# A change to a kernel

A Trainium2 kernel in raw Bass. Each change is traced through the code before it is run; then its result is given, and at the end why.

## The kernel

This version passes the check below. Parts that the changes do not touch are left out, as marked.

~~~python
import math
import concourse.bass as bass
from concourse import mybir
from contextlib import ExitStack
FP32 = mybir.dt.float32
BF16 = mybir.dt.bfloat16
I32 = mybir.dt.int32
ALU = mybir.AluOpType
ACT = mybir.ActivationFunctionType
AX = mybir.AxisListType
P = 128
class Signal:
    def __init__(self, sem, per_layer, before=0):
        self.sem, self.per_layer, self.before = sem, per_layer, before
    def at(self, layer, k):
        return layer * self.per_layer + (self.before + k)
class Chain:
    def __init__(self, eng, sem):
        self.eng, self.sem, self.n = eng, sem, 0
    def step(self, ins):
        ins.then_inc(self.sem, 1)
        self.n += 1
    def wait(self):
        self.eng.wait_ge(self.sem, self.n)
    def restart(self):
        if self.n:
            self.wait()
            self.eng.sem_clear(self.sem)
            self.n = 0
def slot_plan(n_nodes, n_edges, n_tiles):
    mean = (n_edges - n_nodes) / n_nodes
    tail, law, beyond = 1.0, math.exp(-mean), []
    for k in range(4 * int(mean) + 64):
        tail -= law
        beyond.append(n_nodes * max(tail, 0.0))
        law *= mean / (k + 1)
    plan = []
    for t in range(n_tiles):
        most = 0.05 if t == 0 else P * t
        plan.append(next(k for k, b in enumerate(beyond) if b <= most))
    return [max(k, 8) for k in plan[::-1]]
def build(nc, x, src, dst, w_p, b_p, w_q, w_h, w_u, w_mix, v_cols, out):
    N, D = x.shape
    L = w_mix.shape[0]
    E = src.shape[0]
    T = -(-N // P)
    NP = T * P
    LAST = N - (T - 1) * P
    PADS = NP - N
    EP, EC = 125, E // 125
    HC = 25
    HCH = EC // HC
    PLAN = slot_plan(N, E, T)
    KW = PLAN[T - 1]
    LENT = PLAN[0]
    PLAN[T - 1] = KW - LENT
    assert PADS and PLAN[T - 1] > 0
    STRIDE = 8
    WL = KW + STRIDE
    NW = -(-(E // STRIDE + 1) // 16) * 16
    RW = D + KW + 4
    NODE, DEG, ARCS, START = (KW + i for i in range(4))
    BATCHES = [(0, 7), (7, 13), (13, 19), (19, T)]
    SP_LEN = STRIDE * (NW - 1) + WL
    BINS = 64
    BB = BINS // 4
    GW = 4
    GROUPS = []
    for t in range(T):
        full, rest = divmod(PLAN[t], GW)
        k0 = 0
        sizes = [GW] + [rest] * (rest > 0) + [GW] * (full - 1)
        if t == T - 1:
            full, rest = divmod(PLAN[t] - 1, GW)
            sizes = [GW] + [rest] * (rest > 0) + [GW] * (full - 1) + [1]
        for j, nk in enumerate(sizes):
            GROUPS.append((t, j, k0, nk))
            k0 += nk
    NG = len(GROUPS)
    R = 16
    W = 2 * D + 1
    slot_before, slot_total = [], [0] * R
    for n, (_, _, _, nk) in enumerate(GROUPS):
        slot_total[n % R] += 16 * nk
        slot_before.append(slot_total[n % R])
    tile_groups = [[n for n, g in enumerate(GROUPS) if g[0] == t] for t in range(T)]
    END = {tile_groups[t][-1]: t for t in range(T)}
    CLOSE = {tile_groups[t][-1 - (t == T - 1)]: t for t in range(T)}
    CH = [(c, min(4, T - c)) for c in range(0, T, 4)]
    NC = len(CH)
    INV_N = 1.0 / N
    BN_EPS, LN_EPS, STD_EPS, SLOPE, DELTA = 1e-5, 1e-5, 1e-30, 0.01, 4.0
    ctx = ExitStack()
    with ctx:
        def sb(name, shape, dt=FP32):
            return ctx.enter_context(nc.sbuf_tensor(name, shape, dt))
        def sem(name):
            return ctx.enter_context(nc.semaphore(name))
        src_pad = nc.dram_tensor("src_pad", [SP_LEN], I32).ap()
        windows = nc.dram_tensor("windows", [NW, WL], I32).ap()
        rank_dram = nc.dram_tensor("rows_by_rank", [NP, RW], FP32).ap()
        p0_table = nc.dram_tensor("p_by_node", [NP, W], FP32).ap()
        p_table = nc.dram_tensor("p_by_rank", [NP, 2 * D], FP32).ap()
        wide = sb("wide_ident", [P, LAST + P])
        ident, shift = wide[:, LAST:], wide[:, 0:P]
        ones_d = sb("ones_d", [P, P])
        centre = sb("centre", [P, P])
        node_no = sb("node_no", [P, T], I32)
        plan_sb = sb("plan_sb", [P, T])
# ... lines 110 to 141 left out
        G = sb("G", [P, R, GW, W])
        G_flat = G[:, :, :, :].rearrange("p r k f -> p (r k f)")
        def carver(flat, size):
            taken = [0]
            def carve(n):
                at = taken[0]
                taken[0] += n
                assert taken[0] <= size
                return flat[:, at:at + n]
            return carve
        carve = carver(base_flat, 5 * T * D)
        place = carve(2 * BINS * T).rearrange("p (a f) -> p a f", a=2)
# ... lines 154 to 161 left out
        before_b = carve(P // 2).bitcast(BF16)
        carve = carver(G_flat, R * GW * W)
        hot_lo = carve(P * HC)[0:EP, :].bitcast(BF16).rearrange("p (b j c) -> p b j c", b=2, c=HC)
        hot_hi = carve(T * HC)[0:EP, :].bitcast(BF16).rearrange("p (b j c) -> p b j c", b=2, c=HC)
        dst_i = carve(EC)[0:EP, :].bitcast(I32)
        digit_i = carve(2 * EC)[0:EP, :].bitcast(I32).rearrange("p (b c) -> p b c", b=2)
        digit_b = carve(EC)[0:EP, :].bitcast(BF16).rearrange("p (b c) -> p b c", b=2)
        carve = carver(G_flat, R * GW * W)
        p_nat = carve(T * W).rearrange("p (t f) -> p t f", f=W)
        rows_flat = carve(T * RW)
        rows = rows_flat.rearrange("p (t f) -> p t f", f=RW)
        rows_i = rows_flat.bitcast(I32).rearrange("p (t f) -> p t f", f=RW)
        carve = carver(G_flat, R * GW * W)
        cb = carve(3 * 2 * 4 * D).rearrange("p (k b f) -> p k b f", k=3, b=2)
        o_sb = carve(2 * 4 * D).rearrange("p (b f) -> p b f", b=2)
# ... lines 177 to 200 left out
        ex_rank = sb("ex_rank", [P, 1], I32)
        acc = sb("acc", [P, 2, GW, D])
        msq = sb("msq", [P, 2, D])
        var = sb("var", [P, 2, D])
# ... lines 205 to 212 left out
        ps = ctx.enter_context(nc.psum_tensor("ps", [P, 8, 512], FP32))
# ... lines 214 to 228 left out
        s_row = sem("window_rows_known")
        s_wing = [sem(f"windows_gathered{b}") for b in range(len(BATCHES))]
        s_ready = sem("rows_ready")
        s_rowd = sem("rows_scattered")
# ... lines 233 to 246 left out
        w_turned = Signal(sem("own_weights_product"), 1)
        w_ready = Signal(sem("own_weights_ready"), 1)
        p_shift = Signal(sem("p_weight_sums"), 1)
        base_ready = Signal(sem("bases_ready"), NC)
        extras_done = Signal(sem("extras_done"), 1)
        s_dch = sem("dve_step")
        s_turn = sem("pool_turns")
        s_gT = sem("arc_counts_turned")
        s_most = sem("extra_counts_known")
        s_mostT = sem("extra_counts_turned")
        s_extra = sem("extra_counts_ready")
        x_arc = sem("extra_arcs_named")
        x_src = sem("extra_sources_gathered")
        x_node = sem("extra_nodes_named")
        x_p = sem("extra_rows_gathered")
        x_rank = sem("extra_ranks_known")
        x_q = sem("extra_rows_by_rank_gathered")
        s_xch = sem("dve_extra_step")
        gathered = [Signal(sem(f"gathered{i}"), slot_total[i]) for i in range(R)]
        dve_used = Signal(sem("groups_compared"), NG)
        rank_kept = Signal(sem("ranks_kept"), NG)
        pe_used = Signal(sem("groups_summed"), NG)
        lent_sums = Signal(sem("lent_sums_copied"), 1)
        lent_extremes = Signal(sem("lent_extremes_copied"), 1)
        lent_moved = Signal(sem("lent_rows_moved"), 1)
        mean_sq = Signal(sem("squared_means"), T)
        low_ready = Signal(sem("extremes_ready"), T)
        var_ready = Signal(sem("variance_ready"), T)
        std_ready = Signal(sem("deviation_ready"), T)
        agg_turned = Signal(sem("aggregates_turned"), T)
        agg_copied = Signal(sem("aggregates_copied"), T)
        z_done = Signal(sem("update_products"), T)
        z_copied = Signal(sem("update_first_part"), T)
        u_ready = Signal(sem("update_ready"), T)
        u_turned = Signal(sem("update_turned"), T)
        u_copied = Signal(sem("update_copied"), T)
        bn_scaled = Signal(sem("mix_weights_scaled"), 1)
        bn_ready = Signal(sem("bn_folded"), 1)
        bn_var = Signal(sem("bn_variance"), 1)
        s_bnlog = sem("bn_log")
        bn_sd = Signal(sem("bn_inverse_deviation"), 1)
        bias_ps = Signal(sem("mix_bias_product"), 1)
        bias_ready = Signal(sem("mix_bias_ready"), 1)
# ... lines 290 to 314 left out
        def rows_out(c):
            return 16 * sum(CH[i][1] for i in range(c % 2, c + 1, 2))
        block = ctx.enter_context(nc.Block())
        def hot(t):
            return slice(t * P, (t + 1) * P)
        def cols(c):
            t0, nt = CH[c]
            return slice(t0 * P, (t0 + nt) * P)
        def over_bins(ap):
            return ap.rearrange("p (q f) -> p q f", q=4)
        @block.sync
        def _(sp):
# ... lines 327 to 340 left out
            sp.wait_ge(s_info, 1)
            for c, (t0, nt) in enumerate(CH):
                sp.wait_ge(s_p0, c + 1)
                sp.dma_start(p0_table[t0 * P:(t0 + nt) * P, :].rearrange("(t p) f -> p t f", p=P),
# ... lines 345 to 352 left out
            def of_layer(w, l):
                return w[l]
            def update_weights(l):
                sp.dma_start(w_u_sb[:, :, :], of_layer(w_u, l)).then_inc(s_wu, 16)
                sp.dma_start(w_q_sb[:, :], of_layer(w_q, l)).then_inc(s_wu, 16)
                sp.dma_start(w_h_sb[:, :], of_layer(w_h, l)).then_inc(s_wu, 16)
            def mix_weights(l):
                sp.dma_start(w_mix_sb[:, :], of_layer(w_mix, l)).then_inc(s_wa, 16)
                sp.dma_start(v_sb[:, :], of_layer(v_cols, l)).then_inc(s_wa, 16)
            update_weights(0)
            mix_weights(0)
            for l in range(L - 1):
# ... lines 365 to 368 left out
                update_weights(l + 1)
                for c, (t0, nt) in enumerate(CH):
                    sp.wait_ge(p_copied.sem, p_copied.at(l, c + 1))
                    sp.dma_start(p_table[t0 * P:(t0 + nt) * P, :].rearrange("(t p) f -> p t f", p=P),
# ... lines 373 to 377 left out
        def _(pool):
# ... lines 379 to 413 left out
            for b, (t0, t1) in enumerate(BATCHES):
                for t in range(t0, t1):
                    g.indirect_dma_start(win_i[:, t, :], None, windows,
                                         bass.IndirectOffsetOnAxis(ap=row_i[:, t:t + 1], axis=0),
                                         bounds_check=NW - 1, oob_is_err=False).then_inc(s_wing[b], 16)
            pool.wait_ge(s_info, 1)
            pool.wait_ge(s_xn, 32)
            for b, (t0, t1) in enumerate(BATCHES):
                pool.wait_ge(s_ready, b + 1)
                pool.sem_inc(s_turn, 1)
                for t in range(t0, t1):
                    g.indirect_dma_start(rank_dram, bass.IndirectOffsetOnAxis(ap=rank_i[:, t:t + 1], axis=0),
                                         rows[:, t, :], None, bounds_check=NP - 1,
                                         oob_is_err=False).then_inc(s_rowd, 16)
            def extras(l):
                with pool.If(pool.value_load(extra_i[0:1, T:T + 1], min_val=0, max_val=T * E) > 0):
                    with pool.Fori(0, T) as t:
                        more = pool.value_load(extra_i[0:1, bass.ds(t, 1)], min_val=0, max_val=T * E)
                        with pool.If(more > 0):
                            with pool.Fori(0, more):
                                pool.wait_ge(x_arc, 1)
                                pool.sem_clear(x_arc)
                                g.indirect_dma_start(ex_src[:, :], None,
                                                     src_pad.rearrange("(e a) -> e a", a=1),
                                                     bass.IndirectOffsetOnAxis(ap=ex_arc[:, :], axis=0))\
                                    .then_inc(x_src, 16)
                                pool.wait_ge(x_node, 1)
                                pool.sem_clear(x_node)
                                g.indirect_dma_start(ex_row[:, :], None, p0_table,
                                                     bass.IndirectOffsetOnAxis(ap=ex_node[:, :], axis=0))\
                                    .then_inc(x_p, 16)
                                if l:
                                    pool.wait_ge(x_rank, 1)
                                    pool.sem_clear(x_rank)
                                    g.indirect_dma_start(ex_row[:, 0:2 * D], None, p_table,
                                                         bass.IndirectOffsetOnAxis(ap=ex_rank[:, :], axis=0))\
                                        .then_inc(x_q, 16)
                        pool.nop()
                    pool.nop()
                pool.nop()
            def gather(l):
                for n, (t, _, k0, nk) in enumerate(GROUPS):
# ... lines 456 to 460 left out
                    if n >= R:
                        pool.wait_ge(dve_used.sem, dve_used.at(l, n - R + 1))
                        pool.wait_ge(pe_used.sem, pe_used.at(l, n - R + 1))
                        if l == 0:
# ... lines 465 to 476 left out
            for t in range(T):
                pool.wait_ge(f_done, t + 1)
                g.indirect_dma_start(out, bass.IndirectOffsetOnAxis(ap=index[:, t, NODE:NODE + 1], axis=0),
                                     o_sb[:, (t // 4) % 2, (t % 4) * D:(t % 4 + 1) * D], None,
                                     bounds_check=N - 1, oob_is_err=False).then_inc(f_out[(t // 4) % 2], 16)
            for c in (NC - 2, NC - 1):
                pool.wait_ge(f_out[c % 2], rows_out(c))
        @block.tensor
        def _(pe):
            mm = nc.tensor.matmul
            cnt = ps[:, 0, 0:T]
            def count(b, first, last):
                for c in range(HC):
                    ins = mm(cnt, hot_lo[:, b, :, c], hot_hi[:, b, :, c],
                             start=first and c == 0, stop=last and c == HC - 1)
                return ins
            pe.wait_ge(s_digits, 1)
            count(0, True, False).then_inc(s_hist, 1)
            with pe.Fori(0, (HCH - 1) // 2 - 1) as i:
                pe.wait_ge(s_digits, 2 * i + 2)
                count(1, False, False).then_inc(s_hist, 1)
                pe.wait_ge(s_digits, 2 * i + 3)
                count(0, False, False).then_inc(s_hist, 1)
            pe.wait_ge(s_digits, HCH - 1)
            count(1, False, False).then_inc(s_hist, 1)
            pe.wait_ge(s_digits, HCH)
            count(0, False, True).then_inc(s_hist, 1)
            pe.wait_ge(s_const, 4)
            pe.wait_ge(s_deg, 1)
# ... lines 506 to 516 left out
            for s in range(NC + 1):
# ... lines 518 to 525 left out
                if c >= 0:
# ... lines 527 to 530 left out
                    mm(ps[:, 2 + c % 2, 0:nt * D].rearrange("p (t d) -> p t d", d=D), ones_f[0:1, :],
                       b_p_sb[0:1, :].rearrange("p (t d) -> p t d", t=1).to_broadcast([1, nt, D]),
                       start=True, stop=False)
                    for i in range(nt):
                        ins = mm(ps[:, 2 + c % 2, i * D:(i + 1) * D], uT[:, hot(t0 + i)], w_p_sb[:, :],
                                 start=False, stop=i == nt - 1)
                    ins.then_inc(s_np, 1)
            pe.wait_ge(s_idx, 1)
# ... lines 539 to 541 left out
            def project(l, c):
                t0, nt = CH[c]
                if c == 0:
                    pe.wait_ge(s_wc, 32 * (l + 2))
                pe.wait_ge(h_ready.sem, h_ready.at(l, c + 1))
                if c >= 2:
                    pe.wait_ge(p_added.sem, p_added.at(l, c - 1))
                for i in range(nt):
                    ins = mm(ps[:, 4 + c % 2, i * D:(i + 1) * D], hT[:, hot(t0 + i)], w_p_sb[:, :],
                             start=True, stop=True)
                ins.then_inc(p_ps.sem, 1)
# ... lines 553 to 564 left out
            def own_weights(l):
                pe.wait_ge(w_summed.sem, w_summed.at(l, 1))
                mm(ps[:, 7, 0:3 * D], w_q_sb[:, :], w_sum[:, :], start=True, stop=True).then_inc(w_turned.sem, 1)
            def weight_sums(l):
                pe.wait_ge(s_wc, 32 * (l + 2))
                mm(ps[:, 6, 0:D], ones_d[:, :], w_p_sb[:, :], start=True, stop=True).then_inc(p_shift.sem, 1)
            def sums(l, n):
                t, j, _, nk = GROUPS[n]
                out_ps = ps[:, t % 2, 0:2 * D]
                if j == 0:
                    if t == 0:
                        pe.wait_ge(extras_done.sem, extras_done.at(l, 1))
                    if t % 4 == 0:
                        pe.wait_ge(base_ready.sem, base_ready.at(l, t // 4 + 1))
                    if t >= 2:
                        pe.wait_ge(var_ready.sem, var_ready.at(l, t - 1))
                    mm(out_ps, ident[:, :], base[:, t, S1:S2 + 1, :].rearrange("p a d -> p (a d)"),
                       start=True, stop=False)
                    if t == T - 1:
                        pe.wait_ge(lent_sums.sem, lent_sums.at(l, 1))
                        mm(out_ps, shift[0:PADS, :], base[0:PADS, 0, S1:S2 + 1, :].rearrange("p a d -> p (a d)"),
                           start=False, stop=False)
                        pe.wait_ge(lent_extremes.sem, lent_extremes.at(l, 1))
                        for i, own in ((2, TOP), (3, LOW)):
                            mm(ps[:, 6, i * D:(i + 1) * D], shift[0:PADS, :], base[0:PADS, 0, own, :],
                               start=True, stop=False)
                            ins = mm(ps[:, 6, i * D:(i + 1) * D], ident[0:LAST, :], base[0:LAST, t, own, :],
                                     start=False, stop=True)
                        ins.then_inc(lent_moved.sem, 1)
                pe.wait_ge(gathered[n % R].sem, gathered[n % R].at(l, slot_before[n]))
                for k in range(nk):
                    ins = mm(out_ps, ident[:, :], G[:, n % R, k, 0:2 * D],
                             start=False, stop=n in END and k == nk - 1)
                ins.then_inc(pe_used.sem, 1)
            def turn(l, t):
                pe.wait_ge(std_ready.sem, std_ready.at(l, t + 1))
                pe.wait_ge(low_ready.sem, low_ready.at(l, t + 1))
                if t >= 2:
                    pe.wait_ge(agg_copied.sem, agg_copied.at(l, t - 1))
                for i in range(4):
                    ins = nc.tensor.transpose(ps[:, 2 + t % 2, i * D:(i + 1) * D],
                                              agg[:, t % 2, i * D:(i + 1) * D], ident[:, :])
                ins.then_inc(agg_turned.sem, 1)
            def update(l, t):
                z = ps[:, 4 + t % 2, 0:3 * D]
                if t == 0:
                    pe.wait_ge(w_ready.sem, w_ready.at(l, 1))
                if t >= 2:
                    pe.wait_ge(u_ready.sem, u_ready.at(l, t - 1))
                mm(z, hT[:, hot(t)], w_own[:, :], start=True, stop=False)
                pe.wait_ge(agg_copied.sem, agg_copied.at(l, t + 1))
                for i in range(4):
                    ins = mm(z, aggT[:, t % 2, i * D:(i + 1) * D], w_u_sb[:, i, :], start=False, stop=i == 3)
                ins.then_inc(z_done.sem, 1)
            def turn_update(l, t):
                pe.wait_ge(u_ready.sem, u_ready.at(l, t + 1))
                if t >= 1:
                    pe.wait_ge(u_copied.sem, u_copied.at(l, t))
                nc.tensor.transpose(ps[:, 7, 0:D], u_sb[:, t % 2, :], ident[:, :]).then_inc(u_turned.sem, 1)
            def stage_a(l):
                own_weights(l)
                for n in range(NG + 5):
                    if n < NG:
                        sums(l, n)
                    if n == 1 and l < L - 1:
                        weight_sums(l)
                    if n - 4 in END:
                        turn_update(l, END[n - 4])
                    if n - 2 in END:
                        update(l, END[n - 2])
                    if n - 1 in END:
                        turn(l, END[n - 1])
            def mix(l, c):
                w = CH[c][1] * D
                if c >= 1:
                    pe.wait_ge(biased.sem, biased.at(l, c))
                mm(ps[:, 0, 0:w], w_mix_bn[:, :], uT[:, cols(c)], start=True, stop=True).then_inc(mixed.sem, 1)
            def variances(l, c):
                w = CH[c][1] * D
                pe.wait_ge(csq.sem, csq.at(l, c + 1))
                if c >= 1:
                    pe.wait_ge(ln_log.sem, ln_log.at(l, c))
                mm(ps[:, 1, 0:w], ones_d[:, :], cb[:, 1, c % 2, 0:w], start=True, stop=True).then_inc(var_ps.sem, 1)
            def centre_rows(l, c):
                w = CH[c][1] * D
                if c >= 2:
                    pe.wait_ge(normed.sem, normed.at(l, c - 1))
                mm(ps[:, 2 + c % 2, 0:w], centre[:, :], hT[:, cols(c)], start=True, stop=False)
                pe.wait_ge(leaked.sem, leaked.at(l, c + 1))
                mm(ps[:, 2 + c % 2, 0:w], centre[:, :], cb[:, 0, c % 2, 0:w], start=False,
                   stop=True).then_inc(centred.sem, 1)
            def add_input(l, c):
                t0, nt = CH[c]
                y = ps[:, 6 + c % 2, 0:nt * D]
                if c == 0:
                    pe.wait_ge(bias_ready.sem, bias_ready.at(l, 1))
                if c >= 2:
                    pe.wait_ge(f_done, CH[c - 1][0])
                mm(y, ident[:, :], x_r[:, t0:t0 + nt, :].rearrange("p t d -> p (t d)"), start=True, stop=False)
                pe.wait_ge(h_ready.sem, h_ready.at(l, c + 1))
                for i in range(nt):
                    ins = mm(y[:, i * D:(i + 1) * D], hT[:, hot(t0 + i)], ident[:, :], start=False, stop=i == nt - 1)
                ins.then_inc(f_turned, 1)
            def stage_b(l, next_layer):
                pe.wait_ge(bn_scaled.sem, bn_scaled.at(l, 1))
                for s in range(NC + 2):
# ... lines 671 to 677 left out
                    if s < NC:
                        centre_rows(l, s)
                    if s >= 2 and next_layer:
                        project(l, s - 2)
                    if s >= 2 and not next_layer:
                        add_input(l, s - 2)
            for l in range(L):
# ... lines 685 to 687 left out
        def _(act):
# ... lines 689 to 700 left out
            def project(l, c):
                t0, nt = CH[c]
                act.wait_ge(p_added.sem, p_added.at(l, c + 1))
                f(base[:, t0:t0 + nt, SQR, :], base[:, t0:t0 + nt, TOP, :], ACT.Square).then_inc(p_copied.sem, 1)
# ... lines 705 to 713 left out
            def bases(l):
                act.wait_ge(p_copied.sem, p_copied.at(l, 0))
                for c, (t0, nt) in enumerate(CH):
                    if l:
                        f(hT[:, cols(c)], hT[:, cols(c)], ACT.Identity, bias=neg_one[:, 0:1])
                    f(base[:, t0:t0 + nt, LOW, :], base[:, t0:t0 + nt, TOP, :], ACT.Copy)
                    for t in range(t0, t0 + nt):
                        ins = f(base[:, t, S1:S2 + 1, :], base[:, t, TOP:SQR + 1, :], ACT.Copy,
                                scale=self_w[:, t:t + 1])
                    ins.then_inc(base_ready.sem, 1)
            def keep_ranks(l, n):
                t, _, k0, nk = GROUPS[n]
                act.wait_ge(gathered[n % R].sem, gathered[n % R].at(l, slot_before[n]))
                f(index[:, t, k0:k0 + nk], G[:, n % R, 0:nk, 2 * D], ACT.Copy).then_inc(rank_kept.sem, 1)
            def square_mean(l, t):
                act.wait_ge(pe_used.sem, pe_used.at(l, tile_groups[t][-1] + 1))
                if t >= 2:
                    act.wait_ge(var_ready.sem, var_ready.at(l, t - 1))
                if t == 0:
                    f(base[0:PADS, 0, S1:S2 + 1, :], ps[0:PADS, 0, 0:2 * D].rearrange("p (a d) -> p a d", d=D),
                      ACT.Copy).then_inc(lent_sums.sem, 1)
                f(msq[:, t % 2, :], ps[:, t % 2, 0:D], ACT.Square, scale=rdeg[:, t:t + 1]).then_inc(mean_sq.sem, 1)
            def deviation(l, t):
                act.wait_ge(var_ready.sem, var_ready.at(l, t + 1))
                f(agg[:, t % 2, 2 * D:3 * D], agg[:, t % 2, 3 * D:4 * D], ACT.Sqrt,
                  bias=eps_std[:, 0:1]).then_inc(std_ready.sem, 1)
            def copy_turned(l, t):
                act.wait_ge(agg_turned.sem, agg_turned.at(l, t + 1))
                if t >= 2:
                    act.wait_ge(z_done.sem, z_done.at(l, t - 1))
                f(aggT[:, t % 2, :], ps[:, 2 + t % 2, :], ACT.Copy).then_inc(agg_copied.sem, 1)
            def copy_product(l, t):
                act.wait_ge(z_done.sem, z_done.at(l, t + 1))
                if t >= 2:
                    act.wait_ge(u_turned.sem, u_turned.at(l, t - 1))
                f(u_sb[:, t % 2, :], ps[:, 4 + t % 2, 0:D], ACT.Copy).then_inc(z_copied.sem, 1)
            def copy_update(l, t):
                if t == 0:
                    act.wait_ge(s_wa, 32 * (l + 1))
                act.wait_ge(u_turned.sem, u_turned.at(l, t + 1))
                f(uT[:, hot(t)], ps[:, 7, 0:D], ACT.Identity, bias=v_sb[:, 5:6]).then_inc(u_copied.sem, 1)
            def stage_a(l):
                bases(l)
                for n in range(NG + 5):
                    if n - 4 in END:
                        copy_update(l, END[n - 4])
                    if n - 2 in END:
                        copy_product(l, END[n - 2])
                    if n - 1 in END:
                        deviation(l, END[n - 1])
                        copy_turned(l, END[n - 1])
                    if l == 0 and n < NG:
                        keep_ranks(l, n)
                    if n in END:
                        square_mean(l, END[n])
            def add_bias(l, c):
                w = CH[c][1] * D
                act.wait_ge(mixed.sem, mixed.at(l, c + 1))
                if c >= 2:
                    act.wait_ge(centred.sem, centred.at(l, c - 1))
                f(cb[:, 0, c % 2, 0:w], ps[:, 0, 0:w], ACT.Identity, bias=mix_bias[:, 0:1]).then_inc(biased.sem, 1)
            def square_centred(l, c):
                w = CH[c][1] * D
                act.wait_ge(centred.sem, centred.at(l, c + 1))
                if c >= 2:
                    act.wait_ge(normed.sem, normed.at(l, c - 1))
                f(cb[:, 1, c % 2, 0:w], ps[:, 2 + c % 2, 0:w], ACT.Square).then_inc(csq.sem, 1)
            def inverse_deviation(l, c):
                w = CH[c][1] * D
                act.wait_ge(var_ps.sem, var_ps.at(l, c + 1))
                f(cb[:, 1, c % 2, 0:w], ps[:, 1, 0:w], ACT.Ln, bias=eps_ln[:, 0:1]).then_inc(ln_log.sem, 1)
                act.wait_ge(ln_log.sem, ln_log.at(l, c + 1))
                f(cb[:, 1, c % 2, 0:w], cb[:, 1, c % 2, 0:w], ACT.Exp, scale=-0.5).then_inc(ln_sd.sem, 1)
            def exponential(l, c):
                w = CH[c][1] * D
                act.wait_ge(negpart.sem, negpart.at(l, c + 1))
                f(cb[:, 2, c % 2, 0:w], cb[:, 2, c % 2, 0:w], ACT.Exp).then_inc(expd.sem, 1)
            def final_deviation(c):
                nt = CH[c][1]
                act.wait_ge(f_var, c + 1)
                f(fsd[:, 0, c % 2, 0:nt], fmv[:, c % 2, 0:nt, 1], ACT.Ln, bias=eps_ln[:, 0:1]).then_inc(f_log, 1)
                act.wait_ge(f_log, c + 1)
                f(fsd[:, 0, c % 2, 0:nt], fsd[:, 0, c % 2, 0:nt], ACT.Exp, scale=-0.5).then_inc(f_sd, 1)
            def final_norm(c):
                act.wait_ge(f_shift, c + 1)
                if c >= 2:
                    act.wait_ge(f_out[c % 2], rows_out(c - 2))
                for i in range(CH[c][1]):
                    f(o_sb[:, c % 2, i * D:(i + 1) * D], ps[:, 6 + c % 2, i * D:(i + 1) * D], ACT.Identity,
                      scale=fsd[:, 0, c % 2, i:i + 1], bias=fsd[:, 1, c % 2, i:i + 1]).then_inc(f_done, 1)
            def stage_b(l, next_layer):
# ... lines 805 to 810 left out
                for s in range(NC + 3):
                    if 0 <= s - 2 < NC:
                        exponential(l, s - 2)
                    if s < NC:
                        add_bias(l, s)
                    if s >= 3 and next_layer:
                        project(l, s - 3)
                    if s >= 3 and not next_layer:
                        final_deviation(s - 3)
                    if 0 <= s - 1 < NC:
                        inverse_deviation(l, s - 1)
                    if s >= 3 and not next_layer:
                        final_norm(s - 3)
                    if s < NC:
# ... lines 825 to 829 left out
        def _(dve):
            v = nc.vector
            ch = Chain(dve, s_dch)
            TT, TS, STT = v.tensor_tensor, v.tensor_scalar, v.scalar_tensor_tensor
# ... lines 834 to 841 left out
            def hots(b, at):
                lo = digit_b[:, 0:1, bass.ds(at, HC)]
                hi = digit_b[:, 1:2, bass.ds(at, HC)]
                TT(hot_lo[:, b, :, :], digits[0:EP, :, :], lo.to_broadcast([EP, P, HC]), ALU.is_equal)
                TT(hot_hi[:, b, :, :], digits[0:EP, 0:T, :], hi.to_broadcast([EP, T, HC]),
                   ALU.is_equal).then_inc(s_digits, 1)
# ... lines 848 to 858 left out
            dve.wait_ge(s_deg, 1)
            ch.step(STT(key_b[:, :], deg[:, :], float(BINS - 2), real[:, :], ALU.min, ALU.add))
            ch.wait()
            dve.wait_ge(s_pre, 1)
            ch.step(v.memset(small[:, 1, :], 1.0))
            ch.step(v.memset(place[:, 1, :], 1.0))
            ch.wait()
            ch.step(v.tensor_tensor_scan(small[:, 2, :], small[:, 1, :], ps[:, 1, 32:32 + T], 0.0, ALU.mult, ALU.add))
            ch.wait()
            ch.step(TT(small[:, 3, :], small[:, 2, :], ps[:, 1, 32:32 + T], ALU.subtract))
            ch.wait()
            ch.step(TT(start[:, :], small[:, 3, :], ps[:, 1, 0:T], ALU.add))
            ch.wait()
            ch.step(v.tensor_copy(start_i[:, :], start[:, :]))
# ... lines 873 to 902 left out
            def win(i, t0, t1, w, o=0):
                return win_f[:, i, :].rearrange("p (t k) -> p t k", k=WL)[:, t0:t1, o:o + w]
            def per_node(ap, t0, t1, w):
                return ap[:, t0:t1].rearrange("p (t a) -> p t a", a=1).to_broadcast([P, t1 - t0, w])
            ch.step(TS(small[:, 1, :], deg[:, :], -1.0, None, ALU.add))
            for b, (t0, t1) in enumerate(BATCHES):
                dve.wait_ge(s_wing[b], 16 * (t1 - t0))
                ch.step(v.tensor_copy(win(0, t0, t1, WL), win_i[:, t0:t1, :]))
                w = WL
                for i, by in enumerate((4, 2, 1)):
                    w -= by
                    ch.wait()
# ... lines 915 to 917 left out
                    ch.wait()
                    ch.step(TT(win(0, t0, t1, w), win(0, t0, t1, w), win(1, t0, t1, w), ALU.add))
                ch.wait()
                wk = win(1, t0, t1, KW)
# ... lines 922 to 927 left out
                ch.wait()
                ch.step(v.tensor_reduce(small[:, 2, t0:t1], wk, AX.X, ALU.add))
                ch.wait()
                ch.step(TT(arcs_nat[:, t0:t1], deg[:, t0:t1], small[:, 2, t0:t1], ALU.subtract))
# ... lines 932 to 937 left out
                ch.wait()
                ch.step(TT(rows_i[:, t0:t1, D:D + KW], wk, per_node(node_nat, t0, t1, KW), ALU.add))
                ch.wait()
                dve.sem_inc(s_ready, 1)
# ... lines 942 to 946 left out
            dve.wait_ge(s_rows, 1)
            ch.step(TS(small[:, 0, :], deg_r[:, :], 1.0, None, ALU.add))
            ch.wait()
            ch.step(v.reciprocal(rdeg[:, :], small[:, 0, :]))
# ... lines 951 to 961 left out
            ch.wait()
            ch.step(v.tensor_reduce(extra_f[:, T:T + 1], extra_f[:, 0:T], AX.X, ALU.add))
            ch.step(v.tensor_tensor_scan(extra_f[:, T + 1:], small[0:1, 1, :], extra_f[:, 0:T], 0.0,
                                         ALU.mult, ALU.add))
            ch.wait()
            ch.step(TT(extra_f[:, T + 1:], extra_f[:, T + 1:], extra_f[:, 0:T], ALU.subtract))
# ... lines 968 to 970 left out
            def project(l, c):
                t0, nt = CH[c]
                if c == 0:
                    dve.wait_ge(s_wc, 32 * (l + 2))
                dve.wait_ge(p_ps.sem, p_ps.at(l, c + 1))
                TT(base[:, t0:t0 + nt, TOP, :], ps[:, 4 + c % 2, 0:nt * D].rearrange("p (t d) -> p t d", d=D),
                   (b_p_low if l >= 0 else b_p_sb)[:, :].rearrange("p (t d) -> p t d", t=1).to_broadcast([P, nt, D]),
                   ALU.add).then_inc(p_added.sem, 1)
            for c in range(NC):
                project(-1, c)
# ... lines 981 to 985 left out
            def compare(l, n):
                t, j, _, nk = GROUPS[n]
                own = tile_groups[t]
                rest = GROUPS[own[1]][3] < GW
                dve.wait_ge(gathered[n % R].sem, gathered[n % R].at(l, slot_before[n]))
                if j <= rest:
                    return
                here = G[:, n % R, :, 0:D]
                if j == 1 + rest:
                    first, odd = G[:, own[0] % R, :, 0:D], own[1]
                    for i, op in ((0, ALU.max), (1, ALU.min)):
                        ins = TT(acc[:, i, :, :], first, here, op)
                        if rest:
                            ch.step(ins)
                    if rest:
                        ch.wait()
                        w = GROUPS[odd][3]
                        for i, op in ((0, ALU.max), (1, ALU.min)):
                            ins = TT(acc[:, i, 0:w, :], acc[:, i, 0:w, :], G[:, odd % R, 0:w, 0:D], op)
                    ins.then_inc(dve_used.sem, 2 + rest)
                    if t == T - 1:
                        dve.wait_ge(dve_used.sem, dve_used.at(l, n + 1))
                        dve.wait_ge(lent_moved.sem, lent_moved.at(l, 1))
                        for i, op in ((0, ALU.max), (1, ALU.min)):
                            ch.step(TT(acc[:, i, 0, :], acc[:, i, 0, :], ps[:, 6, (2 + i) * D:(3 + i) * D], op))
                        ch.wait()
                    return
                dve.wait_ge(dve_used.sem, dve_used.at(l, n))
                if n not in CLOSE and n in END:
                    TT(acc[:, 0, 0, :], acc[:, 0, 0, :], here[:, 0, :], ALU.max)
                    TT(acc[:, 1, 0, :], acc[:, 1, 0, :], here[:, 0, :], ALU.min).then_inc(dve_used.sem, 1)
                    return
                TT(acc[:, 0, :, :], acc[:, 0, :, :], here, ALU.max)
                TT(acc[:, 1, :, :], acc[:, 1, :, :], here, ALU.min).then_inc(dve_used.sem, 1)
            def own_weights(l):
                dve.wait_ge(s_wu, 48 * (l + 1))
                TT(w_sum[:, :], w_u_sb[:, 0, :], w_u_sb[:, 1, :], ALU.add).then_inc(w_summed.sem, 1)
                dve.wait_ge(w_turned.sem, w_turned.at(l, 1))
                v.tensor_copy(w_own[:, D:3 * D], ps[:, 7, D:3 * D])
                TT(w_own[:, 0:D], ps[:, 7, 0:D], w_h_sb[:, :], ALU.add).then_inc(w_ready.sem, 1)
            def extras(l):
                xc = Chain(dve, s_xch)
                valid, pos, new = ex_f[:, 0:1], ex_f[:, 1:2], ex_f[:, 2:3]
                def of_tile(ap, t):
                    return ap[:, bass.ds(t, 1)]
                def of_base(i, k, t):
                    return base[:, bass.ds(t, 1), i:i + k, :].rearrange("p a k d -> p (a k d)")
                got, used = ex_row[:, 0:2 * D], ex_p[:, 0:2 * D]
                total = dve.value_load(extra_i[0:1, T:T + 1], min_val=0, max_val=T * E)
                with dve.If(total > 0):
                    dve.wait_ge(base_ready.sem, base_ready.at(l, NC))
                    with dve.Fori(0, T) as t:
                        more = dve.value_load(extra_i[0:1, bass.ds(t, 1)], min_val=0, max_val=T * E)
                        ahead = dve.value_load(extra_i[0:1, bass.ds(t + (T + 1), 1)], min_val=0, max_val=T * E)
                        done = dve.snap(l * total + ahead) if l else ahead
                        done_by_rank = dve.snap((l - 1) * total + ahead) if l > 1 else ahead
                        xc.step(v.tensor_copy(ex_k[:, :], of_tile(plan_sb, t)))
                        xc.restart()
                        with dve.If(more > 0):
                            with dve.Fori(0, more) as j:
                                xc.step(TT(valid, ex_k[:, :], of_tile(g_r, t), ALU.is_lt))
                                xc.step(TT(pos, ex_k[:, :], of_tile(start_r, t), ALU.add))
                                xc.wait()
                                xc.step(TT(ex_arc[:, :], pos, valid, ALU.mult))
                                xc.wait()
                                dve.sem_inc(x_arc, 1)
                                dve.wait_ge(x_src, 16 * (done + j) + 16)
                                xc.step(TT(new, ex_src[:, :], of_tile(node_f, t), ALU.subtract))
                                xc.wait()
                                xc.step(TT(new, new, valid, ALU.mult))
                                xc.wait()
                                xc.step(TT(ex_node[:, :], new, of_tile(node_f, t), ALU.add))
                                xc.step(TS(ex_k[:, :], ex_k[:, :], 1.0, None, ALU.add))
                                xc.wait()
                                dve.sem_inc(x_node, 1)
                                dve.wait_ge(x_p, 16 * (done + j) + 16)
                                if l:
                                    xc.step(v.tensor_copy(ex_rank[:, :], ex_row[:, 2 * D:W]))
                                    xc.wait()
                                    dve.sem_inc(x_rank, 1)
                                    dve.wait_ge(x_q, 16 * (done_by_rank + j) + 16)
                                xc.step(TT(of_base(TOP, 1, t), of_base(TOP, 1, t), got[:, 0:D], ALU.max))
                                xc.step(TT(of_base(LOW, 1, t), of_base(LOW, 1, t), got[:, 0:D], ALU.min))
                                xc.step(TS(used, got, valid, None, ALU.mult))
                                xc.wait()
                                xc.step(TT(of_base(S1, 2, t), of_base(S1, 2, t), used, ALU.add))
                                xc.restart()
                        dve.nop()
                    dve.nop()
                dve.nop()
            def close(l, n):
                dve.wait_ge(dve_used.sem, dve_used.at(l, n + 1))
                both = ((0, ALU.max), (1, ALU.min))
                for i, op in both:
                    ch.step(TT(acc[:, i, 0:2, :], acc[:, i, 0:2, :], acc[:, i, 2:4, :], op))
                ch.wait()
                for i, op in both:
                    ch.step(TT(acc[:, i, 0, :], acc[:, i, 0, :], acc[:, i, 1, :], op))
                ch.wait()
            def extremes(l, t):
                dve.wait_ge(dve_used.sem, dve_used.at(l, tile_groups[t][-1] + 1))
                dve.wait_ge(base_ready.sem, base_ready.at(l, t // 4 + 1))
                if t >= 2:
                    dve.wait_ge(agg_turned.sem, agg_turned.at(l, t - 1))
                ch.step(TT(agg[:, t % 2, 0:D], acc[:, 0, 0, :], base[:, t, TOP, :], ALU.max))
                TT(agg[:, t % 2, D:2 * D], acc[:, 1, 0, :], base[:, t, LOW, :], ALU.min).then_inc(low_ready.sem, 1)
                if t == 0:
                    dve.wait_ge(low_ready.sem, low_ready.at(l, 1))
                    v.tensor_copy(base[0:PADS, 0, TOP, :], acc[0:PADS, 0, 0, :])
                    v.tensor_copy(base[0:PADS, 0, LOW, :], acc[0:PADS, 1, 0, :]).then_inc(lent_extremes.sem, 1)
            def variance(l, t):
                dve.wait_ge(mean_sq.sem, mean_sq.at(l, t + 1))
                ch.step(STT(var[:, t % 2, :], ps[:, t % 2, D:2 * D], rdeg[:, t:t + 1], msq[:, t % 2, :],
                            ALU.mult, ALU.subtract))
                ch.wait()
                TS(agg[:, t % 2, 3 * D:4 * D], var[:, t % 2, :], 0.0, None, ALU.max).then_inc(var_ready.sem, 1)
            def combine(l, t):
                U, z = u_sb[:, t % 2, :], ps[:, 4 + t % 2, :]
                dve.wait_ge(z_copied.sem, z_copied.at(l, t + 1))
                ch.step(STT(U, z[:, D:2 * D], amp[:, t:t + 1], U, ALU.mult, ALU.add))
                ch.wait()
                STT(U, z[:, 2 * D:3 * D], att[:, t:t + 1], U, ALU.mult, ALU.add).then_inc(u_ready.sem, 1)
            def statistics(l, t):
                dve.wait_ge(u_copied.sem, u_copied.at(l, t + 1))
                n = PADS if t == 0 else 0
                ch.step(v.bn_stats(bstats[:, t, :], uT[:, t * P + n:(t + 1) * P]))
            def stage_a(l):
                own_weights(l)
                if l:
                    dve.wait_ge(p_stored.sem, p_stored.at(l - 1, 16 * NC))
                dve.sem_inc(s_dturn, 1)
                extras(l)
                dve.sem_inc(extras_done.sem, 1)
                for n in range(NG + 7):
                    if n - 6 in END:
                        statistics(l, END[n - 6])
                    if n - 4 in END:
                        combine(l, END[n - 4])
                    if n - 1 in END:
                        variance(l, END[n - 1])
                    if n == 2 and l < L - 1:
                        dve.wait_ge(p_shift.sem, p_shift.at(l, 1))
                        ch.step(STT(b_p_low[:, :], ps[:, 6, 0:D], -float(D), b_p_sb[:, :], ALU.mult, ALU.add))
                    if n < NG:
                        compare(l, n)
                        if n in CLOSE:
                            close(l, n)
                        if n in END:
                            extremes(l, END[n])
                ch.wait()
                v.bn_aggr(mv[:, 0:2], bstats[:, :, :].rearrange("p t s -> p (t s)")).then_inc(bn_var.sem, 1)
                dve.wait_ge(s_wa, 32 * (l + 1))
                ch.step(TS(beta_up[:, :], v_sb[:, 4:5], 1.0, None, ALU.add))
                dve.wait_ge(bn_sd.sem, bn_sd.at(l, 1))
                TS(w_mix_bn[:, :], w_mix_sb[:, :], v_sb[:, 0:1], mv[:, 5:6], ALU.mult, ALU.mult)\
                    .then_inc(bn_scaled.sem, 1)
                ch.step(STT(mv[:, 7:8], mv[:, 5:6], mv[:, 0:1], v_sb[:, 0:1], ALU.mult, ALU.mult))
                ch.wait()
                TT(mv[:, 6:7], v_sb[:, 1:2], mv[:, 7:8], ALU.subtract).then_inc(bn_ready.sem, 1)
                dve.wait_ge(bias_ps.sem, bias_ps.at(l, 1))
                TT(mix_bias[:, :], ps[:, 7, 0:1], v_sb[:, 2:3], ALU.add).then_inc(bias_ready.sem, 1)
            def leak(l, c):
                t_c = cb[:, 0, c % 2, 0:CH[c][1] * D]
                dve.wait_ge(biased.sem, biased.at(l, c + 1))
                STT(t_c, t_c, SLOPE, t_c, ALU.mult, ALU.max).then_inc(leaked.sem, 1)
            def norm(l, c):
                w = CH[c][1] * D
                dve.wait_ge(ln_sd.sem, ln_sd.at(l, c + 1))
                STT(hT[:, cols(c)], ps[:, 2 + c % 2, 0:w], v_sb[:, 3:4], cb[:, 1, c % 2, 0:w],
                    ALU.mult, ALU.mult).then_inc(normed.sem, 1)
                dve.wait_ge(normed.sem, normed.at(l, c + 1))
                TS(cb[:, 2, c % 2, 0:w], hT[:, cols(c)], v_sb[:, 4:5], 0.0, ALU.add, ALU.min)\
                    .then_inc(negpart.sem, 1)
            def elu_plus_one(l, c):
                w = CH[c][1] * D
                dve.wait_ge(expd.sem, expd.at(l, c + 1))
                STT(hT[:, cols(c)], hT[:, cols(c)], beta_up[:, 0:1], cb[:, 2, c % 2, 0:w], ALU.add, ALU.max)\
                    .then_inc(h_ready.sem, 1)
            def final_statistics(c):
                nt = CH[c][1]
                dve.wait_ge(f_turned, c + 1)
                for i in range(nt):
                    ch.step(v.bn_stats(fstats[:, i, :], ps[:, 6 + c % 2, i * D:(i + 1) * D]))
                ch.wait()
                for i in range(nt):
                    ch.step(v.bn_aggr(fmv[:, c % 2, i, :], fstats[:, i, :]))
                ch.wait()
                dve.sem_inc(f_var, 1)
            def final_shift(c):
                nt = CH[c][1]
                dve.wait_ge(f_sd, c + 1)
                STT(fsd[:, 1, c % 2, 0:nt], fmv[:, c % 2, 0:nt, 0], -1.0, fsd[:, 0, c % 2, 0:nt],
                    ALU.mult, ALU.mult).then_inc(f_shift, 1)
            def stage_b(l, next_layer):
                for s in range(NC + 3):
                    if s >= 3 and next_layer:
                        project(l, s - 3)
                    if s >= 3 and not next_layer:
                        final_statistics(s - 3)
                    if 0 <= s - 2 < NC:
                        elu_plus_one(l, s - 2)
                    if s < NC:
                        leak(l, s)
                    if s >= 3 and not next_layer:
                        final_shift(s - 3)
                    if 0 <= s - 1 < NC:
# ... lines 1192 to 1196 left out
def kernel(x, src, dst, L0_gnn_Mw, L0_gnn_Mb, L0_gnn_Uw, L0_gnn_Ub, L0_gnn_bn_g, L0_gnn_bn_b,
# ... lines 1198 to 1202 left out
    L, D = Mw.shape[0], Mw.shape[1]
# ... lines 1204 to 1210 left out
    arrays = {k: np.ascontiguousarray(a) for k, a in arrays.items()}
    nc = bacc.Bacc("TRN2", target_bir_lowering=False, num_devices=1)
    args = [nc.dram_tensor(f"in_{k}", a.shape, mybir.dt.from_np(a.dtype), kind="ExternalInput").ap()
            for k, a in arrays.items()]
    out = nc.dram_tensor("out_h", arrays["x"].shape, FP32, kind="ExternalOutput").ap()
    build(nc, *args, out)
    r = run_bass_kernel_spmd(nc, [{f"in_{k}": a for k, a in arrays.items()}], core_ids=[0])
    return r.results[0]["out_h"]
~~~

## The check

Each version is built for the chip and then run in the instruction-level simulator with its race detector on. The run must end, and the outputs must be finite and agree with the reference within bounds. A version can fail by a data race, a semaphore race, a deadlock, NaN or inf, wrong values, a read of memory that it has not written, or a refusal by the build. The simulator fills memory that was never written with NaN and refuses most reads of bytes that still belong to an earlier tile.

## Change 1, to the kernel above

~~~diff
--- before.py
+++ after.py
@@ -85,6 +85,7 @@
         slot_before.append(slot_total[n % R])
     tile_groups = [[n for n, g in enumerate(GROUPS) if g[0] == t] for t in range(T)]
     END = {tile_groups[t][-1]: t for t in range(T)}
+    FOLD = {n: i for i, n in enumerate(n for n in range(NG) if GROUPS[n][3] > 2)}
     CLOSE = {tile_groups[t][-1 - (t == T - 1)]: t for t in range(T)}
     CH = [(c, min(4, T - c)) for c in range(0, T, 4)]
     NC = len(CH)
@@ -265,6 +266,7 @@
         gathered = [Signal(sem(f"gathered{i}"), slot_total[i]) for i in range(R)]
         dve_used = Signal(sem("groups_compared"), NG)
         rank_kept = Signal(sem("ranks_kept"), NG)
+        folded = Signal(sem("groups_folded"), len(FOLD))
         pe_used = Signal(sem("groups_summed"), NG)
         lent_sums = Signal(sem("lent_sums_copied"), 1)
         lent_extremes = Signal(sem("lent_extremes_copied"), 1)
@@ -591,10 +593,13 @@
                             ins = mm(ps[:, 6, i * D:(i + 1) * D], ident[0:LAST, :], base[0:LAST, t, own, :],
                                      start=False, stop=True)
                         ins.then_inc(lent_moved.sem, 1)
+                if n in FOLD:
+                    pe.wait_ge(folded.sem, folded.at(l, FOLD[n] + 1))
                 pe.wait_ge(gathered[n % R].sem, gathered[n % R].at(l, slot_before[n]))
-                for k in range(nk):
+                left = min(nk, 2)
+                for k in range(left):
                     ins = mm(out_ps, ident[:, :], G[:, n % R, k, 0:2 * D],
-                             start=False, stop=n in END and k == nk - 1)
+                             start=False, stop=n in END and k == left - 1)
                 ins.then_inc(pe_used.sem, 1)
             def turn(l, t):
                 pe.wait_ge(std_ready.sem, std_ready.at(l, t + 1))
@@ -1017,6 +1022,18 @@
                     return
                 TT(acc[:, 0, :, :], acc[:, 0, :, :], here, ALU.max)
                 TT(acc[:, 1, :, :], acc[:, 1, :, :], here, ALU.min).then_inc(dve_used.sem, 1)
+            def fold(l, n):
+                t, j, _, nk = GROUPS[n]
+                own = tile_groups[t]
+                rest = GROUPS[own[1]][3] < GW
+                if j <= rest or n not in FOLD:
+                    return
+                dve.wait_ge(dve_used.sem, dve_used.at(l, n + 1))
+                for g in own[0:j + 1] if j == 1 + rest else [n]:
+                    if g in FOLD:
+                        more = GROUPS[g][3] - 2
+                        TT(G[:, g % R, 0:more, 0:2 * D], G[:, g % R, 0:more, 0:2 * D],
+                           G[:, g % R, 2:2 + more, 0:2 * D], ALU.add).then_inc(folded.sem, 1)
             def own_weights(l):
                 dve.wait_ge(s_wu, 48 * (l + 1))
                 TT(w_sum[:, :], w_u_sb[:, 0, :], w_u_sb[:, 1, :], ALU.add).then_inc(w_summed.sem, 1)
@@ -1128,6 +1145,7 @@
                         ch.step(STT(b_p_low[:, :], ps[:, 6, 0:D], -float(D), b_p_sb[:, :], ALU.mult, ALU.add))
                     if n < NG:
                         compare(l, n)
+                        fold(l, n)
                         if n in CLOSE:
                             close(l, n)
                         if n in END:
~~~

### Trace

**Step 1. The hunks.**
- Hunk 1 adds `FOLD`, a numbering of the groups whose size `nk` is 3 or 4.
- Hunk 2 adds one semaphore, `groups_folded`, raised `len(FOLD)` times per layer.
- Hunk 3, PE `sums`: a wait on `folded` before the group's matmuls, and only slots 0 and 1 of the group are summed. It touches G and PSUM bank `t % 2`.
- Hunk 4, DVE `fold(l, n)`: slots 2.. of a group are added into slots 0.. in place, over columns 0:2D of G, raising `folded`.
- Hunk 5 calls `fold` after `compare` in the DVE loop of `stage_a`.

**Step 2. Does the arithmetic keep the sum?** For nk = 4, `more` = 2: slots 0,1 += slots 2,3, and PE sums slots 0,1. For nk = 3, `more` = 1: slot 0 += slot 2, and slot 1 stays. For nk of 1 or 2, `left = nk` and nothing is folded. The stop flag moves to `left - 1`, the last matmul. Each row is counted once. The add's inputs are disjoint slots, and its output equals its first input element for element. Both inputs are fp32 in SBUF starting at partition 0, which is legal for the Vector engine.

**Step 3. Does the fold spoil extremes or ranks?** The fold overwrites slots that `compare` reads for max and min. `fold` first waits `dve_used.at(l, n + 1)`, which the last TT of `compare` that reads G raises. For j == 1+rest that TT raises by `2 + rest`, covering the first groups too. In the case with rest, the TTs reading `first` were stepped and awaited by `ch.wait()`. Without rest, the max TT precedes the min TT, which carries the increment, on an in-order queue. `keep_ranks` reads column 2D, and the fold ends at 2D. No shared byte.

**Step 4. Does the count name the right group?** `fold` at j = 1+rest visits `own[0:j+1]` in ascending order, then one group each time. With `[4,3,4]` the increments are for own[0], own[1], own[2], the order of `FOLD`. Group sizes do not depend on the layer, so `folded.at(l, FOLD[n] + 1)` matches. Slot reuse: the DMA refill waits `pe_used`, and PE has waited `folded` for that group, so a refill follows the fold.

**Step 5. When does the fold of a tile's first group happen?** `if j <= rest or n not in FOLD: return` defers own[0] to loop trip own[0]+1, or own[0]+2 with a rest group. Formerly PE could sum own[0] once it was gathered; now it stands still until DVE gets there. So every DVE wait up to that trip must be satisfiable without PE passing `sums(own[0])`. Real tile sizes are needed.

**Step 6. Sizes.** The batches (0,7),(7,13),(13,19),(19,T) suggest 6 tiles at the end, T = 25, so N lies in 3073..3199. E is a multiple of 3125 and the histogram loop needs HCH odd. N = 3125 with E = 53125 (HCH = 17, mean 16) fits; this is an inference, as the shapes are not printed. Poisson(16) has cumulative values .022 at 8, .043 at 9, .077 at 10, .127 at 11, .193 at 12. PLAN[t] needs cumulative ≥ 1 − 128(24−t)/3125:
- t=0: .017 gives 8. Sizes [4,4], groups 0,1.
- t=1: .058 gives 10. Sizes [4,2,4], groups 2,3,4.
- t=2: .099 gives 11. Sizes [4,3,4], groups 5,6,7.
- t=3: .140 gives 12. Sizes [4,4,4], groups 8,9,10.

So END holds 1, 4, 7, 10.

**Step 7. The p_shift wait.** DVE at n == 2 waits `p_shift`, which PE raises after `sums(1)`. Tile 0 has no rest, so fold(1) releases groups 0 and 1 at trip 1. PE passes both and issues `weight_sums`. This closes for PLAN[0] = 8. If PLAN[0] were not a multiple of 4, the release of group 0 would sit behind this wait, and the kernel would stop there.

**Step 8. variance and combine.** `variance(0)` at trip 2 needs ACT `square_mean(0)`, hence pe_used of group 1: released. `combine(0)` at DVE trip 5 needs `z_copied`, hence PE `update(0)` in PE trip 3, after `sums(3)`. Group 2 is released by fold(4) at DVE trip 4, and group 3 has size 2, so it is not in FOLD. Both come before trip 5. Fine.

**Step 9. statistics(0).** DVE trip 7 begins `if n - 6 in END: statistics(l, END[n - 6])`; 7−6 = 1 is in END. It executes `dve.wait_ge(u_copied.sem, u_copied.at(l, 1))`.
- `u_copied` is raised by ACT `copy_update(0)` after `u_turned.at(l, 1)`.
- `u_turned` is raised by PE `turn_update(0)`, in PE trip 5 (`n - 4 in END`), and PE trip 5 starts with `sums(l, 5)`.
- Group 5 has nk = 4, so it is in FOLD, and PE waits `folded.at(l, FOLD[5] + 1)`.
- Group 5 is own[0] of tile 2, whose rest is 1. At DVE trips 5 and 6, j is 0 and 1, so `if j <= rest` returns. Its fold is issued in trip 7, by `fold(l, 7)`, after `statistics` in the same trip.

DVE waits on ACT, ACT on PE, PE on DVE. Could PE issue the transpose past the wait? No: the engine's instruction stream stops at its own wait, and matmuls start in program order. In the old code `sums(5)` needed only gathers, base and `var_ready`, so the ring did not exist.

**Step 10. Does the ring depend on the inferred mean?** It needs END+4 to be the first group of a tile with a rest: a three-group tile followed by one of 9, 10 or 11 slots, among others. With mean 8, plans pass through 8, 9, 10, 11 and should meet it as well. With a much larger mean, PLAN[0] would often not be a multiple of 4, and step 7 becomes the ring. Only particular plans escape both.

**Step 11. Last tile.** PE raises `lent_moved` before its new `folded` wait, so the DVE wait on `lent_moved` adds no ring. The size-1 last group is not in FOLD.

**Step 12. Weighing.** Values, ordering of the G accesses and semaphore counts hold. The fault is the circular wait of step 9: with the inferred plan it occurs on every schedule, in the first layer. Nothing earlier in the changed code fails. The forecast is a hang, with the remaining doubt in the unprinted shapes.

Verdict before the run: it deadlocks (chance of passing: 7 in 100).

### Result

The version deadlocked.

~~~text
DeadlockException: Deadlock detected!
simulate(): machine quiescent with 24 timeline(s) still parked — deadlock:
  core 0 I-10534: parked on SemWait { wait: SyncWait { sync_type: semaphore, id: 187, ant_name: Some("update_copied"), wait_mode: sem_ge_imm, wait_value: Some(1), wait_reg: None }, receive_overhead_ns: 7 }
  core 0 I-5313: parked on SemWait { wait: SyncWait { sync_type: semaphore, id: 172, ant_name: Some("groups_folded"), wait_mode: sem_ge_imm, wait_value: Some(5), wait_reg: None }, receive_overhead_ns: 12 }
  core 0 I-656: parked on SemWait { wait: SyncWait { sync_type: semaphore, id: 170, ant_name: Some("groups_compared"), wait_mode: sem_ge_imm, wait_value: Some(6), wait_reg: None }, receive_overhead_ns: 8 }
  core 0 I-8438: parked on SemWait { wait: SyncWait { sync_type: semaphore, id: 186, ant_name: Some("update_turned"), wait_mode: sem_ge_imm, wait_value: Some(1), wait_reg: None }, receive_overhead_ns: 8 }
[cut]
~~~

## Trying a fix

Step 9 found this ring: DVE is parked on `update_copied` 1, ACT on `update_turned` 1, PE on `groups_folded` 5, which is `FOLD[5] + 1`. DVE's wait must follow `fold(l, 7)`. Step 7's `p_shift` wait has the same slip, so both move behind the fold.

~~~diff
--- before.py
+++ after.py
@@ -1135,13 +1135,8 @@
                 dve.sem_inc(extras_done.sem, 1)
                 for n in range(NG + 7):
-                    if n - 6 in END:
-                        statistics(l, END[n - 6])
                     if n - 4 in END:
                         combine(l, END[n - 4])
                     if n - 1 in END:
                         variance(l, END[n - 1])
-                    if n == 2 and l < L - 1:
-                        dve.wait_ge(p_shift.sem, p_shift.at(l, 1))
-                        ch.step(STT(b_p_low[:, :], ps[:, 6, 0:D], -float(D), b_p_sb[:, :], ALU.mult, ALU.add))
                     if n < NG:
                         compare(l, n)
@@ -1151,4 +1146,9 @@
                         if n in END:
                             extremes(l, END[n])
+                    if n - 6 in END:
+                        statistics(l, END[n - 6])
+                    if n == 2 and l < L - 1:
+                        dve.wait_ge(p_shift.sem, p_shift.at(l, 1))
+                        ch.step(STT(b_p_low[:, :], ps[:, 6, 0:D], -float(D), b_p_sb[:, :], ALU.mult, ALU.add))
                 ch.wait()
                 v.bn_aggr(mv[:, 0:2], bstats[:, :, :].rearrange("p t s -> p (t s)")).then_inc(bn_var.sem, 1)
~~~

`statistics` in trip m needs PE trip m - 2, and every fold that PE needs up to `sums(m - 2)` is now issued by then. The waits of `combine`, `variance` and `extremes` depend only on folds of earlier trips. No count changes, and the last `ch.wait()` still covers the moved steps. The remaining risk is a hazard that the early hang hid, such as one between the folded G bytes and left-out refill lines. Chance of passing: 88 in 100.

The patched version passed the check.

The run confirms that the ring is gone in the simulator; the patched version was not run on a chip. The patch cures the fault and keeps every fold. `statistics` now stands behind the comparisons of its own trip. "DVE's wait must follow `fold(l, 7)`" is too strong: `turn_update` before `sums` in PE's trip would also open the ring. No run tested the `p_shift` move alone, so it is not proven.

## Why change 1 failed

The rule comes from the code: an engine's stream stops at its own wait, so a wait must not stand before the work that its chain of signals needs from the same engine. Before the change `sums` waited for no fold, so `turn_update` behind it could not depend on a later DVE instruction. A chip would hang too: these are real semaphore waits, and the Trainium skill's page on debugging hangs names unsatisfiable waits.

The trace in hindsight. The forecast was right. Step 9 decided it and named three of the parked waits. Steps 6 and 9 rested on unprinted shapes. The printed wait value 5 fits the inferred sizes, though it does not prove N or E. Step 10's remarks on other means were not run, nor was step 7's ring for a PLAN[0] that is not a multiple of 4. The patched version moves that `p_shift` wait behind the fold as well, which matters only for such a plan.

To carry over. When a change makes one engine wait for work that another issues some loop trips late, compare that largest lag with every wait that the late engine meets earlier, including its place within the same trip. Here a two-trip lag met a two-trip distance, and the wait stood first.
